# A change to a kernel

A Trainium2 kernel in raw Bass. Each change is traced through the code before it is run; then its result is given, and at the end why.

## The inputs

From the reference program:

~~~python
kernel_name = 'mk_prb_d1_jaxref_r8_591e25'
~~~

The reference program's inputs, by name, type and shape:

~~~text
L0_attn_x: float32 [8, 256, 128]
L0_attn_WQ: float32 [16, 8, 128]
L0_attn_WK: float32 [16, 8, 128]
L0_attn_WV: float32 [16, 8, 128]
L0_attn_WO: float32 [128, 128]
L0_attn_gamma: float32 [128]
L0_attn_beta: float32 [128]
L0_ffn_expert_tokens: float32 [8, 128]
L0_ffn_W1: float32 [8, 128, 512]
L0_ffn_b1: float32 [8, 512]
L0_ffn_W2: float32 [8, 512, 512]
L0_ffn_b2: float32 [8, 512]
L0_ffn_W3: float32 [8, 512, 128]
L0_ffn_b3: float32 [8, 128]
~~~

## The kernel

This version passes the check below.

~~~python
import numpy as np
import concourse.bass as bass
from concourse import mybir
F32 = mybir.dt.float32
F32R = mybir.dt.float32r
BF16 = mybir.dt.bfloat16
I32 = mybir.dt.int32
U32 = mybir.dt.uint32
ALU = mybir.AluOpType
ACT = mybir.ActivationFunctionType
AX = mybir.AxisListType
NTOK, D, HID, NEXP = 2048, 128, 512, 8
NTT = NTOK // 128
NB, SEQ, NHEAD = 8, 256, 16
NT = 39
NTP = 40
LATE = 3
C_ID, C_MASK, C_BLK, C_CEN = 0, 128, 256, 384
C_TAB = 512
C_P = 1536
C_IT = 1537
C_K = 1577
C_L = 1593
C_G = 1657
C_REP = 1661
C_N = 2173
B_IO, B_TRI, B_ONE, B_LM = 0, 128, 256, 384
B_N = 448
def constants():
    c = np.zeros((128, C_N), np.float32)
    p = np.arange(128)
    c[:, C_ID:C_ID + 128] = np.eye(128)
    c[:, C_MASK:C_MASK + 128] = p[None, :] >= p[:, None]
    same = (p[:, None] // 8) == (p[None, :] // 8)
    c[:, C_BLK:C_BLK + 128] = same
    c[:, C_CEN:C_CEN + 128] = np.eye(128) - same / 8.0
    ex = np.arange(0, 8, 2, dtype=np.float32) / np.float32(8)
    angle = np.power(np.float32(10.0), np.float32(-4.0) * ex).astype(np.float32)
    pos = np.arange(SEQ, dtype=np.float32)
    ang = (pos[None, :] * angle[(p % 8) // 2][:, None]).astype(np.float32).astype(np.float64)
    sgn = np.where(p % 2 == 0, -1.0, 1.0)[:, None]
    g = (1.0 - 2.0 ** (-5.0 - (p // 8)))[:, None]
    up, down = g ** pos[None, :], g ** -pos[None, :].astype(np.float64)
    for n, t in enumerate((np.cos(ang) * up, np.sin(ang) * sgn * up, np.cos(ang) * down, np.sin(ang) * sgn * down)):
        c[:, C_TAB + 256 * n:C_TAB + 256 * (n + 1)] = t
    c[:, C_P] = p
    c[:, C_IT:C_IT + NTP] = np.arange(NTP)
    c[:, C_K:C_K + 16] = 128 * np.arange(16)
    c[:, C_G:C_G + 4] = (p[:, None] // 32) == np.arange(4)[None, :]
    e = np.arange(8)
    c[:, C_L:C_L + 64] = (e[None, :] < e[:, None]).reshape(1, 64)
    m, part, u = p // 32, (p // 8) % 4, p % 8
    for n, use in enumerate((part < 2, part >= 2, part % 2 == 0, part % 2 == 1)):
        c[:, C_REP + 128 * n:C_REP + 128 * (n + 1)] = ((p[:, None] % 32) == (8 * m + u)[None, :]) & use[None, :]
    b = np.zeros((128, B_N), np.float32)
    b[:, B_IO:B_IO + 128] = p[None, :]
    b[:, B_TRI:B_TRI + 128] = p[:, None] < p[None, :]
    b[:, B_ONE:B_ONE + 128] = 1
    b[:, B_LM:B_LM + 64] = (e[None, :] < e[:, None]).reshape(1, 64)
    return c, b
class Queue:
    def __init__(self, sem):
        self.sem, self.n, self.ops = sem, 0, []
    def __call__(self, fn, *needs, sig=True):
        self.ops.append((fn, [x for x in needs if x is not None], sig))
        if sig:
            self.n += 1
            return (self.sem, self.n)
    def dma(self, fn, done, *needs):
        self.ops.append((fn, [x for x in needs if x is not None], done.sem))
        done.n += 16
        return (done.sem, done.n)
    def emit(self, eng):
        seen = {}
        for fn, needs, sig in self.ops:
            for sem, value in (x for n in needs for x in (n if isinstance(n, list) else [n])):
                if seen.get(sem.name, 0) < value:
                    eng.wait_ge(sem, value)
                    seen[sem.name] = value
            ins = fn()
            if sig is True:
                ins.then_inc(self.sem, 1)
            elif sig is not False:
                ins.then_inc(sig, 16)
class DmaSem:
    def __init__(self, sem):
        self.sem, self.n = sem, 0
def moe_retention_kernel(nc, x, wqkv, wvo, gb, etokT, w1, w2, w3, b1t, b23, cf, cb, out):
    def at(name, cols, dt, off, parts=128):
        return nc.alloc_sbuf_tensor_at(name, [parts, cols], dt, offset=off)
    R0 = 16512
    W2H, W2L = R0, R0 + 65536
    W1O, W3O = R0 + 131072, R0 + 147456
    B2O, B3O = R0 + 163840, R0 + 180224
    F0 = R0 + 184320
    w2h = at("w2h", 8 * 2048, F32R, W2H)
    w2l = at("w2l", 8 * 2048, F32R, W2L)
    w1s = at("w1s", 8 * 512, F32, W1O)
    w3s = at("w3s", 8 * 512, F32, W3O)
    b2s = at("b2s", 8 * 512, F32, B2O)
    b3s = at("b3s", 8 * 128, F32, B3O)
    o = F0
    ident = at("ident", 128, F32, o); o += 512
    gidx = at("gidx", NTP, U32, o); o += 160
    sidx = at("sidx", NTP, U32, o); o += 160
    ex = at("ex", NTP, F32, o); o += 160
    exi = at("exi", NTP, I32, o); o += 160
    b1s = at("b1s", 32, F32, o); o += 128
    stg = [at(f"stg{i}", 512, F32, o + 2048 * i) for i in range(4)]; o += 8192
    G0 = o
    xg = [at(f"xg{i}", 128, F32, (o if i < 2 else G0 - 4096 - 1024) + 512 * i) for i in range(4)]; o += 1024
    xf = [at(f"xf{i}", 128, F32, o + 512 * i) for i in range(2)]; o += 1024
    w1c = at("w1c", 512, F32, o); o += 2048
    g1 = at("g1", 512, F32, o); o += 2048
    h1h = at("h1h", 512, F32R, o); o += 2048
    h1l = at("h1l", 512, F32R, o); o += 2048
    g2 = at("g2", 512, F32, o); o += 2048
    h2t = [at(f"h2t{i}", 512, F32, o + 2048 * i) for i in range(2)]; o += 4096
    ys = [at(f"ys{i}", 128, F32, o + 512 * i) for i in range(2)]; o += 1024
    assert o <= 229368
    o = G0
    cs = at("cs", 384, F32, o); o += 1536
    small = at("small", C_REP - C_P, F32, o); o += 512
    cbs = at("cbs", B_N, BF16, o); o += 896
    wq = at("wq", 512, F32, o); o += 2048
    wv = at("wv", 256, F32, o); o += 1024
    gbt = at("gbt", 2, F32, o); o += 32
    et = at("et", 8, F32, o); o += 32
    xr = at("xr", 256, F32, o); o += 1024
    vs = at("vs", 128, F32, o); o += 512
    rt = at("rt", 256, F32, o); o += 1024
    sq = at("sq", 256, F32, o); o += 1024
    rn = at("rn", 256, F32, o); o += 1024
    ob = at("ob", 256, F32, o); o += 1024
    qh = at("qh", 256, F32R, o); o += 1024
    ql = at("ql", 256, F32R, o); o += 1024
    vr = at("vr", 32, F32, o); o += 128
    qr = [at("qr0", 256, F32, o), at("qr1", 256, F32, o + 1024)]; o += 2048
    kr = [at("kr0", 256, F32, o), at("kr1", 256, F32, o + 1024)]; o += 2048
    st = at("st", 96, F32, o); o += 384
    mv = at("mv", 32, F32, o); o += 128
    rstd = at("rstd", 16, F32, o); o += 64
    eps = at("eps", 1, F32, o); o += 32
    assert o <= 229368, o
    A0 = W2H + 40960
    B0 = W2L + 40960
    C0, D0, E0 = W1O + 10240, B2O, W3O + 10240
    o = A0
    oh = [at(f"oh{i}", 128, BF16, o + 256 * i) for i in range(8)]; o += 2048
    bt = at("bt", 16 * NTP, BF16, o); o += 1280
    s1 = at("s1", 128, F32, A0)
    cm = at("cm", 128, F32, A0 + 512)
    sc = at("sc", 128, F32, A0 + 1024)
    s0 = at("s0", 128, F32, A0 + 1536)
    msk = at("msk", 128, BF16, A0 + 2048)
    ne = at("ne", 8, F32, A0 + 2304)
    ce = at("ce", 8, F32, A0 + 2336)
    be = at("be", 8, F32, A0 + 2368)
    dst = at("dst", 32, F32, A0 + 2400)
    dsi = at("dsi", 32, I32, A0 + 2528)
    dhi = at("dhi", 32, I32, A0 + 2656)
    dlo = at("dlo", 32, I32, A0 + 2784)
    dtf = at("dtf", 32, F32, o); o += 128
    dpf = at("dpf", 32, F32, o); o += 128
    tbh = at("tbh", 2 * NTP, F32, o); o += 320
    tbg = at("tbg", NTP, F32, o); o += 160
    tbe = at("tbe", NTP, F32, o - 480 - 256)
    assert o <= A0 + 4096
    xnt = at("xnt", 2048, F32, A0 + 4096)
    pt = [at(f"pt{i}", 512, F32, A0 + 12288 + 2048 * i) for i in range(6)]
    qx = at("qx", 4096, F32R, B0)
    xn = at("xn", 2048, F32, B0)
    kst = [at(f"kst{i}", 1024, F32R, B0 + 16384 + 4096 * i) for i in range(2)]
    gt = at("gt", 1024, BF16, B0 + 20480)
    eq = at("eq", 1024, BF16, B0 + 22528)
    vm = [at(f"vm{i}", 640, F32, C0 + 2560 * i) for i in range(2)]
    kt = at("kt", 128, F32, C0 + 5120)
    smt = at("smt", 128, F32, C0 + 5632)
    tab = at("tab", 1024, F32, D0)
    tmp = at("tmp", 512, F32, E0)
    repf = at("repf", 512, F32, A0 + 12288 + 10240)
    repm = at("repm", 2048, F32R, D0 + 4096)
    kh = at("kh", 256, F32R, E0 + 4096)
    kl = at("kl", 256, F32R, E0 + 5120)
    ps = [nc.alloc_psum_tensor(f"ps{i}", [128, 512], F32) for i in range(8)]
    xnd = nc.dram_tensor("xnd", (NTOK, D), F32, kind="Internal").ap()
    cmask, cblk, ccen = (cs[:, 128 * i:128 * i + 128] for i in range(3))
    pcol = small[:, C_P - C_P:C_P - C_P + 1]
    iot = small[:, C_IT - C_P:C_IT - C_P + NTP]
    grp = lambda g: small[:, C_G - C_P + g:C_G - C_P + g + 1]
    k128 = small[:, C_K - C_P:C_K - C_P + 16]
    lm8 = small[:, C_L - C_P:C_L - C_P + 64]
    b_io, b_tri, b_one = (cbs[:, 128 * i:128 * i + 128] for i in range(3))
    b_lm = cbs[:, B_LM:B_LM + 64]
    S = lambda name: nc.alloc_semaphore(name)
    pe, act, dve, pool, sp = (Queue(S(f"q_{n}")) for n in ("pe", "act", "dve", "pool", "sp"))
    d_const, d_x, d_xn = DmaSem(S("d_const")), DmaSem(S("d_x")), DmaSem(S("d_xn"))
    d_bias, d_w13, d_b2 = DmaSem(S("d_bias")), DmaSem(S("d_w13")), DmaSem(S("d_b2"))
    d_xr = DmaSem(S("d_xr"))
    d_stg = [DmaSem(S(f"d_stg{i}")) for i in range(4)]
    d_g = [DmaSem(S(f"d_g{i}")) for i in range(4)]
    d_s = DmaSem(S("d_s"))
    V, A, G, T = nc.vector, nc.scalar, nc.gpsimd, nc.tensor
    r3 = lambda ap, a, b: ap.rearrange("p (a b) -> p a b", a=a, b=b)
    xt = x.rearrange("(t p) d -> p t d", p=128)
    xv = xn[:].rearrange("p (t d) -> p t d", d=128)
    d_x4 = [DmaSem(S(f"d_x{i}")) for i in range(4)]
    e_x = []
    for i in range(4):
        e_x.append(sp.dma(lambda i=i: nc.sync.dma_start(xv[:, 4 * i:4 * i + 4, :], xt[:, 4 * i:4 * i + 4, :]), d_x4[i]))
    for dst_, src_ in ((ident[:], cf[:, 0:128]), (cs[:], cf[:, 128:512]), (small[:], cf[:, C_P:C_REP]),
                       (tmp[:, 0:B_N], cb), (et[:], etokT), (wq[:], wqkv), (wv[:], wvo), (gbt[:], gb),
                       (tab[:], cf[:, C_TAB:C_TAB + 1024]), (repf[:], cf[:, C_REP:C_N])):
        e_c = act.dma(lambda a=dst_, b=src_: nc.scalar.dma_start(a, b), d_const)
    for c in range(2):
        e_vz = pool(lambda c=c: G.memset(vm[c][:], 0.0))
    act.dma(lambda: nc.scalar.dma_start(b1s[:], b1t), d_bias)
    e_b = act.dma(lambda: nc.scalar.dma_start(b3s[:], b23[:, 4096:5120].partition_broadcast(128)), d_bias)
    def load13(es, *needs):
        act.dma(lambda: nc.scalar.dma_start(w1s[:].rearrange("p (e k) -> p e k", e=8)[:, es],
                                            w1[es].rearrange("e p k -> p e k")), d_w13, *needs)
        return act.dma(lambda: nc.scalar.dma_start(
            w3s[:].rearrange("p (e c k) -> p e c k", e=8, c=4)[:, es].rearrange("p e c k -> p (e c) k"),
            w3[es].rearrange("e (c p) k -> p (e c) k", p=128)), d_w13, *needs)
    e_w13 = load13(slice(0, 8 - LATE))
    w2src = w2.rearrange("e (c p) k -> e c p k", p=128)
    pieces = []
    for e in range(8):
        for c in range(4):
            pieces.append((w2src[e, c], w2h[:, e * 2048 + c * 512:][:, 0:512], w2l[:, e * 2048 + c * 512:][:, 0:512]))
    last_lo = [None] * 4
    staged = [0]
    w_done = {}
    EARLY = 4 * (8 - LATE)
    def stage(after=()):
        i = staged[0]
        staged[0] += 1
        src, hi, lo = pieces[i]
        b = i % 4
        ld = sp.dma(lambda: nc.sync.dma_start(stg[b][:], src), d_stg[b], last_lo[b])
        h = act(lambda: A.copy(hi, stg[b][:]), ld, *after)
        w_done["h"] = h
        if i >= EARLY and i % 3:
            last_lo[b] = dve(lambda: V.tensor_tensor(lo, stg[b][:], hi, ALU.subtract), h)
            w_done["v"] = last_lo[b]
        else:
            last_lo[b] = pool(lambda: G.tensor_tensor(lo, stg[b][:], hi, ALU.subtract), h)
            w_done["p"] = last_lo[b]
    e_eps = dve(lambda: V.memset(eps[:], 1e-5))
    for t in range(16):
        e = dve(lambda t=t: V.bn_stats(st[:, 6 * t:6 * t + 6], xn[:, 128 * t:128 * t + 128]), e_x[t // 4])
    for t in range(16):
        e = dve(lambda t=t: V.bn_aggr(mv[:, 2 * t:2 * t + 2], st[:, 6 * t:6 * t + 6]), e)
    mvv = mv[:].rearrange("p (t k) -> p t k", k=2)
    e = act(lambda: A.activation(rstd[:], mvv[:, :, 1], ACT.Sqrt, bias=eps[:]), e)
    e = dve(lambda: V.reciprocal(rstd[:], rstd[:]), e)
    e_xn = []
    for t in range(16):
        e_xn.append(dve(lambda t=t: V.tensor_scalar(xn[:, 128 * t:128 * t + 128], xn[:, 128 * t:128 * t + 128],
                                                  mv[:, 2 * t:2 * t + 1], rstd[:, t:t + 1], ALU.subtract, ALU.mult), e))
    e_cb = dve(lambda: V.tensor_copy(cbs[:], tmp[:, 0:B_N]), e_c)
    e_st = sp.dma(lambda: nc.sync.dma_start(xnd.rearrange("(t p) d -> p t d", p=128), xv), d_xn, e_xn[15])
    psd = ps[6][:, 256:392]
    e_xt = []
    for g in range(5):
        for t in range(4 * g, 4 * g + 4 if g < 4 else 0):
            e = e_tr = pe(lambda t=t, g=g: T.transpose(ps[g][:, 128 * (t % 4):128 * (t % 4) + 128],
                                                xn[:, 128 * t:128 * t + 128], ident[:]), e_xn[t], e_c)
        if g < 4:
            e_xt.append(act(lambda g=g: A.copy(xnt[:, 512 * g:512 * g + 512], ps[g][:]), e))
        for t in range(4 * g - 4 if g else 0, 4 * g):
            e_sc = pe(lambda t=t: T.matmul(psd[:, 8 * t:8 * t + 8], xnt[:, 128 * t:128 * t + 128], et[:],
                                           start=True, stop=True, skip_group_check=True), e_xt[g - 1])
    for g in range(4):
        e_rep = pool(lambda g=g: G.tensor_scalar(r3(repm[:], 4, 512)[:, :, 128 * g:128 * g + 128], r3(repf[:], 4, 128),
                                                 grp(g), None, ALU.mult), e_c)
    e_qz = pool(lambda: G.memset(qx[:].bitcast(F32), 0.0), e_st, e_tr)
    e_b3 = pool(lambda: G.tensor_scalar(b3s[:], b3s[:], 0.5, None, ALU.mult), e_b)
    state = {}
    def dispatch():
        def step(fn, *needs):
            state["e"] = dve(fn, state.get("e"), *needs)
        scv = r3(sc[:], 16, 8)
        s_oth = scv.unsqueeze(2).to_broadcast([128, 16, 8, 8])
        s_own = scv.unsqueeze(3).to_broadcast([128, 16, 8, 8])
        four = lambda a: a.rearrange("p (t e f) -> p t e f", t=16, e=8)
        step(lambda: V.tensor_copy(sc[:], psd[:, 0:128]), e_sc, e_st)
        step(lambda: V.tensor_tensor(four(gt[:]), s_oth, s_own, ALU.is_gt))
        yield
        step(lambda: V.tensor_tensor(four(eq[:]), s_oth, s_own, ALU.is_equal))
        yield
        step(lambda: V.tensor_tensor(r3(eq[:], 16, 64), r3(eq[:], 16, 64),
                                     b_lm.unsqueeze(1).to_broadcast([128, 16, 64]), ALU.mult), e_cb)
        step(lambda: V.tensor_tensor(gt[:], gt[:], eq[:], ALU.add))
        yield
        step(lambda: V.tensor_reduce(s0[:], r3(gt[:], 128, 8), AX.X, ALU.add))
        R["gt"] = state["e"]
        step(lambda: V.tensor_scalar(msk[:], s0[:], 2.0, None, ALU.is_lt))
        e_m = state["e"]
        mv3 = r3(msk[:], 16, 8)
        pe(lambda: T.matmul(psd[:, 0:128], b_tri, msk[:], start=True, stop=False, skip_group_check=True), e_m, sig=False)
        for t in range(16):
            e_p = pe(lambda t=t: T.matmul(
                r3(psd[:, 8 * (t + 1):136], 16 - t, 8), b_one,
                mv3[:, t:t + 1, :].to_broadcast([128, 16 - t, 8]), start=False, stop=(t == 15), skip_group_check=True))
        yield
        step(lambda: V.tensor_copy(ne[:], psd[:, 128:136]), e_p)
        step(lambda: V.tensor_tensor(r3(cm[:], 8, 16), ne[:].unsqueeze(2).to_broadcast([128, 8, 16]),
                                     k128.unsqueeze(1).to_broadcast([128, 8, 16]), ALU.is_gt))
        step(lambda: V.tensor_reduce(ce[:], r3(cm[:], 8, 16), AX.X, ALU.add))
        step(lambda: V.tensor_tensor(r3(cm[:, 0:64], 8, 8), ce[:].unsqueeze(1).to_broadcast([128, 8, 8]),
                                     r3(lm8, 8, 8), ALU.mult))
        step(lambda: V.tensor_reduce(be[:], r3(cm[:, 0:64], 8, 8), AX.X, ALU.add))
        step(lambda: V.scalar_tensor_tensor(r3(s0[:], 16, 8), be[:].unsqueeze(1).to_broadcast([128, 16, 8]), 128.0,
                                            r3(psd[:, 0:128], 16, 8), ALU.mult, ALU.add))
        R["psd"] = state["e"]
        yield
        step(lambda: V.scalar_tensor_tensor(s1[:], s0[:], 1.0, msk[:], ALU.add, ALU.mult))
        step(lambda: V.tensor_reduce(dst[:, 0:16], r3(s1[:], 16, 8), AX.X, ALU.max))
        step(lambda: V.tensor_scalar(dst[:, 0:16], dst[:, 0:16], -1.0, None, ALU.add))
        step(lambda: V.scalar_tensor_tensor(s1[:], s0[:], -8192.0, msk[:], ALU.add, ALU.mult))
        step(lambda: V.tensor_reduce(dst[:, 16:32], r3(s1[:], 16, 8), AX.X, ALU.min))
        step(lambda: V.tensor_scalar(dst[:, 16:32], dst[:, 16:32], 8192.0, None, ALU.add))
        step(lambda: V.tensor_copy(dsi[:], dst[:]))
        step(lambda: V.tensor_scalar(dhi[:], dsi[:], 7, None, ALU.logical_shift_right))
        step(lambda: V.tensor_scalar(dlo[:], dsi[:], 127, None, ALU.bitwise_and))
        step(lambda: V.tensor_copy(dtf[:], dhi[:]))
        step(lambda: V.tensor_copy(dpf[:], dlo[:]))
        step(lambda: V.memset(ex[:], 0.0))
        for e_ in range(1, 8):
            step(lambda e_=e_: V.scalar_tensor_tensor(ex[:], iot, be[:, e_:e_ + 1], ex[:], ALU.is_ge, ALU.add))
        step(lambda: V.tensor_copy(exi[:], ex[:]))
        yield
        e0, used = state["e"], None
        bt3 = bt[:].rearrange("p (i k c) -> p i k c", i=8, k=2)
        for j in range(4):
            i8 = slice(8 * j, 8 * j + 8)
            t1 = iot[:, 8 * (j % 2) + 1:8 * (j % 2) + 9]
            e = dve(lambda i8=i8: V.tensor_tensor(bt3[:, :, 1, :], iot.unsqueeze(1).to_broadcast([128, 8, NTP]),
                                                  dtf[:, i8].unsqueeze(2).to_broadcast([128, 8, NTP]), ALU.is_equal),
                    e0, used)
            dve(lambda t1=t1: V.tensor_tensor(bt3[:, :, 0, :], bt3[:, :, 1, :],
                                              t1.unsqueeze(2).to_broadcast([128, 8, NTP]), ALU.mult), e)
            e = dve(lambda: V.tensor_scalar(bt3[:, :, 1, :], bt3[:, :, 1, :], pcol, None, ALU.mult), e)
            for i in range(8 * j, 8 * j + 8):
                e_oh = pool(lambda i=i: G.tensor_scalar(oh[i % 8][:], b_io, dpf[:, i:i + 1], None, ALU.is_equal),
                            used, e0)
            yield
            for i in range(8 * j, 8 * j + 8):
                used = pe(lambda i=i: T.matmul(r3(psd[:, 0:2 * NTP], 2, NTP), oh[i % 8][:], bt3[:, i % 8],
                                               start=(i % 8 == 0), stop=(i % 8 == 7),
                                               skip_group_check=True), e, e_oh, R.get("rt"))
            if j == 0:
                R["psd"] = dve(lambda: V.tensor_copy(tbh[:], psd[:, 0:2 * NTP]), used)
            else:
                R["psd"] = dve(lambda: V.tensor_tensor(tbh[:], tbh[:], psd[:, 0:2 * NTP], ALU.add), used, R["psd"])
        state["e"] = R["psd"]
        step(lambda: V.tensor_scalar(tbg[:], tbh[:, 0:NTP], -1.0, 0.0, ALU.add, ALU.max))
        step(lambda: V.scalar_tensor_tensor(tbg[:], tbg[:], 128.0, tbh[:, NTP:2 * NTP], ALU.mult, ALU.add))
        step(lambda: V.tensor_copy(gidx[:], tbg[:]))
        step(lambda: V.tensor_scalar(tbe[:], tbh[:, 0:NTP], 0.0, 4096.0, ALU.is_equal, ALU.mult))
        step(lambda: V.tensor_tensor(tbe[:], tbe[:], tbg[:], ALU.add))
        step(lambda: V.tensor_copy(sidx[:], tbe[:]))
        yield
    disp = dispatch()
    ov = out.rearrange("(b c p) d -> b p c d", p=128, c=2)
    xrv = x.rearrange("(b c p) d -> b p c d", p=128, c=2)
    mm = lambda o_, l, r, s=True, p=True: T.matmul(o_, l, r, start=s, stop=p, skip_group_check=True)
    R = {}
    d_ob = DmaSem(S("d_ob"))
    tabv = {0: tab[:, 0:512], 1: tab[:, 512:1024]}
    def proj(b, n):
        xs = xnt[:, 256 * b:256 * b + 256]
        for k in range(2):
            e = pe(lambda k=k: mm(ps[n][:, 256 * k:256 * k + 256], wq[:, 256 * n + 128 * k:256 * n + 128 * k + 128], xs),
                   R.get(("qx", 0, b - 1)) if n == 0 else R.get(("kst", 0, b - 1)), e_xt[b // 2], e_c)
        dstb = (qr, kr)[n][b % 2]
        hi, lo = ((qh, ql), (kh, kl))[n]
        e = dve(lambda: V.tensor_tensor(tmp[:], ps[n][:], tabv[n], ALU.mult), e, e_cb, R.get("tmp"))
        R["tmp"] = R["rot", n, b] = dve(lambda: V.tensor_tensor(dstb[:], tmp[:, 0:256], tmp[:, 256:512], ALU.add), e,
                                        R.get(("cross", b - 2)), R.get(("kt", b - 2)))
        e = act(lambda: A.copy(hi[:], dstb[:]), R["tmp"], R.get(("rep", n, b - 1)))
        R["lo", n, b] = pool(lambda: G.tensor_tensor(lo[:], dstb[:], hi[:], ALU.subtract), e, R.get(("rep", n, b - 1)))
    def stack(b, n):
        hi, lo = ((qh, ql), (kh, kl))[n]
        bank = ((ps[0], ps[5]), (ps[1], ps[0]))[n]
        free = (R["kst", 1, b], R.get(("qx", 1, b - 1))) if n == 0 else (R["rot", 1, b], R["rot", 0, b])
        for g in range(4):
            cols = slice(256 * (g // 2), 256 * (g // 2) + 256)
            for k, (src, s_) in enumerate(((hi, True), (lo, False))):
                w = repm[:, 1024 * n + 512 * k + 128 * g:1024 * n + 512 * k + 128 * g + 128]
                e = pe(lambda g=g, src=src, s_=s_, w=w, cols=cols: mm(bank[g % 2][:, cols], w, src[:], s_, not s_),
                       R["lo", n, b], free[g % 2], e_rep)
            R["rep", n, g, b] = R["rep", n, b] = e
    def unstack_k(b):
        for i, bank, eng, copy in ((0, ps[1], act, A.copy), (1, ps[0], dve, V.tensor_copy)):
            R["kst", i, b] = eng(lambda i=i, bank=bank, copy=copy: copy(
                kst[b % 2][:].rearrange("p (j i c) -> p j i c", j=2, i=2)[:, :, i, :], r3(bank[:], 2, 256)),
                                 R["rep", 1, 2 + i, b], R.get(("sc", b - 2)), R.get("gt"))
    def unstack_q(b, i):
        qv = qx[:].rearrange("p (j i m c) -> p j i m c", j=2, i=2, m=4)
        R["qx", i, b] = []
        for eng, copy, ms in ((act, A.copy, (0, 1)), (dve, V.tensor_copy, (2, 3))):
            for m in ms:
                rows = slice(32 * m, 32 * m + 32)
                e = eng(lambda m=m, rows=rows, copy=copy: copy(
                    qv[rows, :, i, m, :], r3(ps[(0, 5)[i]][rows, :], 2, 256)),
                    R["rep", 0, 2 + i, b], R.get(("sc", b - 1)), e_qz)
            R["qx", i, b].append(e)
    def projv(b):
        for c in range(2):
            R["v", b] = pe(lambda c=c: mm(ps[2][:, 128 * c:128 * c + 128],
                                          xnt[:, 256 * b + 128 * c:256 * b + 128 * c + 128], wv[:, 0:128]),
                           R.get(("smt", b - 1)), R.get(("vm", b - 1)))
    def unpackv(b):
        for c in range(2):
            R["vm", b] = act(lambda c=c: A.copy(
                vm[c][:].rearrange("p (g m u) -> p g m u", g=4, m=4)[:, :, :, 0:8],
                ps[2][:, 128 * c:128 * c + 128].rearrange("p (g m u) -> p g m u", g=4, m=4)),
                R["v", b], R.get(("av", b - 1)), e_vz)
        R["vs", b] = act(lambda: A.copy(vs[:], ps[2][:, 0:128]), R["v", b], R.get(("s", b - 1)))
    def ktrans(b):
        e = pe(lambda: T.transpose(ps[2][:, 256:384], kr[b % 2][:, 0:128], ident[:]), R["rot", 1, b], R["vs", b])
        R["kt", b] = act(lambda: A.copy(kt[:], ps[2][:, 256:384]), e, R.get(("s", b - 1)))
    def smat(b):
        R["s", b] = pe(lambda: mm(ps[2][:, 384:512], kt[:], vs[:]), R["kt", b])
        R["smt", b] = dve(lambda: V.tensor_tensor(smt[:], ps[2][:, 384:512], cblk, ALU.mult), R["s", b],
                          R.get(("cross", b - 1)))
    def score(b, i):
        c, g = divmod(i, 4)
        n = 8 * b + i
        bank, p = 3 + n % 2, pt[n % 6]
        qv = qx[:].rearrange("p (g m c i) -> p g m c i", g=4, m=4, c=2)
        R["sc", b] = pe(lambda: mm(r3(ps[bank][:], 4, 128), kst[b % 2][:, 256 * g + 128 * c:256 * g + 128 * c + 128],
                                   qv[:, g, :, c, :]),
                        R["qx", g % 2, b], R["kst", g % 2, b], R.get(("evac", n - 2)))
        if g == 3 or i == 2:
            e = R["evac", n] = act(lambda: A.copy(p[:], ps[bank][:]), R["sc", b], R.get(("avn", n - 6)), e_rep)
            R["p", n] = pool(lambda: G.affine_select(out=r3(p[:], 4, 128), in_=r3(p[:], 4, 128),
                                                     compare_op=ALU.is_ge, fill=0.0, base=0,
                                                     pattern=[[0, 4], [1, 128]], channel_multiplier=-1), e)
        else:
            R["p", n] = R["evac", n] = dve(lambda: V.tensor_tensor(
                r3(p[:], 4, 128), r3(ps[bank][:], 4, 128), cmask.unsqueeze(1).to_broadcast([128, 4, 128]), ALU.mult),
                R["sc", b], R.get(("avn", n - 6)), e_rep)
    def cross(b):
        R["cross", b] = pe(lambda: mm(ps[6][:, 128:256], smt[:], qr[b % 2][:, 128:256], True, False), R["smt", b],
                           R.get(("rt", b - 1)))
    def av(b, c):
        for m in range(4):
            for g in range(4):
                n = 8 * b + 4 * c + g
                e = pe(lambda m=m, g=g, n=n: mm(ps[6][32 * g:32 * g + 32, 128 * c:128 * c + 128],
                                                vm[c][:, 160 * g + 32 * m:160 * g + 32 * m + 32],
                                                pt[n % 6][:, 128 * m:128 * m + 128], c == 0 and m == 0, m == 3),
                       R["p", n], R["vm", b], R.get(("rt", b - 1)), R.get("psd"))
                R["avn", n] = R["av", b] = e
    def evac(b):
        R["rt"] = R["rt", b] = act(lambda: A.copy(rt[:], ps[6][:, 0:256]), R["av", b], R.get(("cen", b - 1)))
    def centre(b):
        for c in range(2):
            e = pe(lambda c=c: mm(ps[7][:, 128 * c:128 * c + 128], rt[:, 128 * c:128 * c + 128], ccen),
                   R["rt", b], R.get(("base", b - 1)))
        R["cen", b] = e
        e = act(lambda: A.activation(sq[:], ps[7][:, 0:256], ACT.Square), e, R.get(("y", b - 1)))
        e = dve(lambda: V.tensor_reduce(vr[:], r3(sq[:], 32, 8), AX.X, ALU.add), e)
        e = act(lambda: A.activation(vr[:], vr[:], ACT.Sqrt, bias=eps[:], scale=0.125), e)
        e = dve(lambda: V.reciprocal(vr[:], vr[:]), e)
        R["rn", b] = dve(lambda: V.tensor_tensor(r3(rn[:], 32, 8), r3(ps[7][:, 0:256], 32, 8),
                                                 vr[:].unsqueeze(2).to_broadcast([128, 32, 8]), ALU.mult), e,
                         R.get(("back", b - 1)))
    def back(b):
        for c in range(2):
            R["back", b] = pe(lambda c=c: T.transpose(ps[7][:, 256 + 128 * c:384 + 128 * c],
                                                      rn[:, 128 * c:128 * c + 128], ident[:]),
                              R["rn", b], R.get(("an", b - 1)))
        R["an", b] = act(lambda: A.activation(sq[:], ps[7][:, 256:512], ACT.Identity, bias=gbt[:, 1:2],
                                              scale=gbt[:, 0:1]), R["back", b])
    def wout(b):
        ld = sp.dma(lambda: nc.sync.dma_start(xr[:].rearrange("p (c d) -> p c d", c=2), xrv[b]), d_xr, R.get(("base", b - 1)))
        for c in range(2):
            R["y", b] = pe(lambda c=c: mm(ps[7][:, 128 * c:128 * c + 128], sq[:, 128 * c:128 * c + 128],
                                          wv[:, 128:256]), R["an", b])
        R["base", b] = dve(lambda: V.tensor_tensor(ob[:], ps[7][:, 0:256], xr[:], ALU.add), R["y", b], ld,
                           R.get(("ost", b - 1)))
        R["ost", b] = sp.dma(lambda: nc.sync.dma_start(ov[b], ob[:].rearrange("p (c d) -> p c d", c=2)),
                             d_ob, R["base", b])
    proj(0, 1)
    proj(0, 0)
    next(disp)
    stack(0, 1)
    unstack_k(0)
    stack(0, 0)
    unstack_q(0, 0)
    unstack_q(0, 1)
    next(disp)
    projv(0)
    unpackv(0)
    for b in range(NB):
        more = b + 1 < NB
        score(b, 0)
        if more:
            proj(b + 1, 1)
        score(b, 1)
        if b:
            centre(b - 1)
        ktrans(b)
        for _ in range(1 if b else 3):
            next(disp, None)
        score(b, 2)
        if more:
            proj(b + 1, 0)
        score(b, 3)
        smat(b)
        if b == 0:
            next(disp)
        score(b, 4)
        av(b, 0)
        if more:
            stack(b + 1, 1)
            unstack_k(b + 1)
        score(b, 5)
        if b:
            back(b - 1)
        score(b, 6)
        cross(b)
        score(b, 7)
        if more:
            stack(b + 1, 0)
            unstack_q(b + 1, 0)
            unstack_q(b + 1, 1)
            projv(b + 1)
        if b == NB - 2:
            e_b2 = act.dma(lambda: nc.scalar.dma_start(b2s[:], b23[:, 0:4096].partition_broadcast(128)), d_b2,
                           R["rep", 0, b + 1], R["rot", 0, b + 1])
        if b:
            wout(b - 1)
        av(b, 1)
        evac(b)
        if more:
            unpackv(b + 1)
        for _ in range(3):
            if staged[0] < EARLY:
                stage()
    for _ in disp:
        pass
    late = [R["av", NB - 1], R["sc", NB - 1], R["cross", NB - 1], R["p", 8 * NB - 1], state["e"]]
    stage(late)
    centre(NB - 1)
    stage(late)
    back(NB - 1)
    stage(late)
    wout(NB - 1)
    while staged[0] < 32:
        stage(late)
    attn_end = [R["y", NB - 1], R["base", NB - 1], R["rn", NB - 1], R["ost", NB - 1], R["p", 8 * NB - 1], state["e"]]
    e_w13b = load13(slice(8 - LATE, 8), *late)
    weights = [w_done["v"], w_done["p"], e_b2]
    X = {}
    regs, vregs = {}, {}
    def gather(t):
        X["g", t] = pool.dma(lambda: nc.gpsimd.indirect_dma_start(
            xg[t % 4][:], None, xnd, bass.IndirectOffsetOnAxis(ap=gidx[:, t:t + 1], axis=0)),
            d_g[t % 4], X.get(("xT", t - 4)), state["e"], e_st, *attn_end, *(weights if t == 2 else []))
    def xtrans(t):
        X["xT", t] = pe(lambda: T.transpose(ps[5][:, 0:128], xg[t % 4][:], ident[:]), X["g", t], X.get(("x", t - 1)))
        X["x", t] = act(lambda: A.copy(xf[t % 2][:], ps[5][:, 0:128]), X["xT", t], X.get(("L1", t - 2)))
    def loadreg(t):
        regs[t] = nc.tensor.value_load(exi[0:1, t:t + 1], min_val=0, max_val=7)
    def fetch(t):
        def copy():
            vregs[t] = nc.vector.value_load(exi[0:1, t:t + 1], min_val=0, max_val=7)
            return V.tensor_copy(w1c[:], w1s[:, bass.ds(vregs[t] * 512, 512)])
        X["w1", t] = dve(copy, X.get(("L1", t - 1)), e_w13b, state["e"], *attn_end)
    def layer1(t):
        def piece(c):
            if c == 0 and t < 2:
                loadreg(t)
            return mm(ps[0][:, 128 * c:128 * c + 128], w1c[:, 128 * c:128 * c + 128], xf[t % 2][:])
        for c in range(4):
            X["L1", t] = pe(lambda c=c: piece(c), X["x", t], X.get(("b1", t - 1)), X["w1", t], *attn_end)
        X["b1", t] = dve(lambda: V.tensor_tensor(
            r3(g1[:], 4, 128), r3(ps[0][:], 4, 128),
            b1s[:, bass.ds(vregs[t] * 4, 4)].unsqueeze(2).to_broadcast([128, 4, 128]), ALU.add),
            X["L1", t], X.get(("h1l", t - 1)), e_b, *attn_end)
        if t + 1 < NT:
            fetch(t + 1)
        X["g1", t] = act(lambda: A.activation(g1[:], g1[:], ACT.Gelu), X["b1", t])
    def high(t):
        X["h1h", t] = act(lambda: A.copy(h1h[:], g1[:]), X["g1", t], X.get(("L2", t - 1)))
    def low(t):
        X["h1l", t] = dve(lambda: V.tensor_tensor(h1l[:], g1[:], h1h[:], ALU.subtract), X["h1h", t], X.get(("L2", t - 1)))
    def layer2(t):
        bank = ps[2]
        def rhs(w, c):
            return w[:, bass.ds(regs[t] * 2048 + 512 * c, 512)]
        for c in range(4):
            cc = slice(128 * c, 128 * c + 128)
            pe(lambda c=c, cc=cc: mm(bank[:], h1h[:, cc], rhs(w2l, c), c == 0, False), X["h1l", t],
               X.get(("b2", t - 1)), *weights, sig=False)
            pe(lambda c=c, cc=cc: mm(bank[:], h1l[:, cc], rhs(w2h, c), False, False), sig=False)
            X["L2", t] = pe(lambda c=c, cc=cc: mm(bank[:], h1h[:, cc], rhs(w2h, c), False, c == 3))
            if c == 1 and t + 2 < NT:
                pe(lambda: loadreg(t + 2), sig=False)
        if t + 1 < NT:
            high(t + 1)
        X["b2", t] = dve(lambda: V.tensor_tensor(g2[:], bank[:], b2s[:, bass.ds(vregs[t] * 512, 512)], ALU.add),
                         X["L2", t], X.get(("T2", t - 1)), e_b2)
        X["g2", t] = act(lambda: A.activation(g2[:], g2[:], ACT.Gelu), X["b2", t])
        if t + 1 < NT:
            low(t + 1)
    def trans2(t):
        for c in range(4):
            X["T2", t] = pe(lambda c=c: T.transpose(ps[3][:, 128 * c:128 * c + 128], g2[:, 128 * c:128 * c + 128],
                                                    ident[:]), X["g2", t], X.get(("h2", t - 1)))
        X["h2", t] = act(lambda: A.copy(h2t[t % 2][:], ps[3][:]), X["T2", t], X.get(("L3", t - 2)))
    def layer3(t):
        bank = ps[4][:, 0:128]
        def rhs(c):
            return w3s[:, bass.ds(regs[t] * 512 + 128 * c, 128)]
        for c in range(4):
            X["L3", t] = pe(lambda c=c: mm(bank, h2t[t % 2][:, 128 * c:128 * c + 128], rhs(c), c == 0, c == 3),
                            X["h2", t], X.get(("ys", t - 1)))
        X["ys", t] = dve(lambda: V.scalar_tensor_tensor(ys[t % 2][:], bank, 0.5, b3s[:, bass.ds(vregs[t] * 128, 128)],
                                                        ALU.mult, ALU.add), X["L3", t], X.get(("add", t - 2)), e_b3)
    def scatter(t):
        X["add", t] = pool.dma(lambda: nc.gpsimd.indirect_dma_start(
            out, bass.IndirectOffsetOnAxis(ap=sidx[:, t:t + 1], axis=0), ys[t % 2][:], None,
            bounds_check=NTOK - 1, oob_is_err=False, compute_op=ALU.add),
            d_s, X["ys", t], X.get(("add", t - 1)), *attn_end)
    gather(0)
    gather(1)
    fetch(0)
    xtrans(0)
    layer1(0)
    gather(2)
    gather(3)
    high(0)
    low(0)
    xtrans(1)
    layer1(1)
    xtrans(2)
    for t in range(NT):
        if t + 4 < NT:
            gather(t + 4)
        layer2(t)
        if t + 3 < NT:
            xtrans(t + 3)
        if t:
            layer3(t - 1)
            scatter(t - 1)
        if t + 2 < NT:
            layer1(t + 2)
        trans2(t)
    layer3(NT - 1)
    scatter(NT - 1)
    pool.ops.append((lambda: None, [X["add", NT - 1]], False))
    with nc.Block() as block:
        @block.sync
        def _(eng):
            sp.emit(eng)
        @block.scalar
        def _(eng):
            act.emit(eng)
        @block.vector
        def _(eng):
            dve.emit(eng)
        @block.gpsimd
        def _(eng):
            pool.emit(eng)
        @block.tensor
        def _(eng):
            pe.emit(eng)
def kernel(**inputs):
    import concourse.bacc as bacc
    from concourse.bass_utils import run_bass_kernel_spmd
    a = {k: np.asarray(v) for k, v in inputs.items()}
    swap = np.arange(128) ^ 1
    wqT = a["L0_attn_WQ"].reshape(128, 128).T
    wkT = a["L0_attn_WK"].reshape(128, 128).T
    wvT = a["L0_attn_WV"].reshape(128, 128).T
    cf, cb = constants()
    arrays = {
        "x": a["L0_attn_x"].reshape(NTOK, D),
        "wqkv": np.concatenate([wqT, wqT[:, swap], wkT, wkT[:, swap]], axis=1),
        "wvo": np.concatenate([wvT, a["L0_attn_WO"]], axis=1),
        "gb": np.stack([a["L0_attn_gamma"], a["L0_attn_beta"]], axis=1),
        "etokT": a["L0_ffn_expert_tokens"].T,
        "w1": a["L0_ffn_W1"], "w2": a["L0_ffn_W2"], "w3": a["L0_ffn_W3"],
        "b1t": a["L0_ffn_b1"].reshape(8, 4, 128).transpose(2, 0, 1).reshape(128, 32),
        "b23": np.concatenate([a["L0_ffn_b2"].reshape(1, 4096), a["L0_ffn_b3"].reshape(1, 1024)], axis=1),
        "cf": cf, "cb": cb,
    }
    arrays = {k: np.ascontiguousarray(v) for k, v in arrays.items()}
    nc = bacc.Bacc("TRN2", target_bir_lowering=False, num_devices=1)
    aps = {k: nc.dram_tensor(f"in_{k}", v.shape, mybir.dt.from_np(v.dtype), kind="ExternalInput").ap()
           for k, v in arrays.items()}
    out = nc.dram_tensor("out_0", (NTOK, D), F32, kind="ExternalOutput").ap()
    moe_retention_kernel(nc, *aps.values(), out)
    r = run_bass_kernel_spmd(nc, [{f"in_{k}": v for k, v in arrays.items()}], core_ids=[0])
    return r.results[0]["out_0"].reshape(8, 256, 128)
~~~

## The check

Each version is built for the chip and then run in the instruction-level simulator with its race detector on. The run must end, and the outputs must be finite and agree with the reference within bounds. A version can fail by a data race, a semaphore race, a deadlock, NaN or inf, wrong values, a read of memory that it has not written, or a refusal by the build. The simulator fills memory that was never written with NaN and refuses most reads of bytes that still belong to an earlier tile.

## Change 1, to the kernel above

~~~diff
--- before.py
+++ after.py
@@ -232,20 +232,25 @@
     staged = [0]
     w_done = {}
     EARLY = 4 * (8 - LATE)
+    def load(i):
+        loaded.append(sp.dma(lambda: nc.sync.dma_start(stg[i % 4][:], pieces[i][0]), d_stg[i % 4], last_lo[i % 4]))
     def stage(after=()):
         i = staged[0]
         staged[0] += 1
         src, hi, lo = pieces[i]
         b = i % 4
-        ld = sp.dma(lambda: nc.sync.dma_start(stg[b][:], src), d_stg[b], last_lo[b])
-        h = act(lambda: A.copy(hi, stg[b][:]), ld, *after)
-        w_done["h"] = h
+        h = act(lambda: A.copy(hi, stg[b][:]), loaded[i], *after)
         if i >= EARLY and i % 3:
             last_lo[b] = dve(lambda: V.tensor_tensor(lo, stg[b][:], hi, ALU.subtract), h)
             w_done["v"] = last_lo[b]
         else:
             last_lo[b] = pool(lambda: G.tensor_tensor(lo, stg[b][:], hi, ALU.subtract), h)
             w_done["p"] = last_lo[b]
+        if i + 4 < len(pieces):
+            load(i + 4)
+    loaded = []
+    for i in range(4):
+        load(i)
     e_eps = dve(lambda: V.memset(eps[:], 1e-5))
     for t in range(16):
         e = dve(lambda t=t: V.bn_stats(st[:, 6 * t:6 * t + 6], xn[:, 128 * t:128 * t + 128]), e_x[t // 4])
@@ -343,7 +348,9 @@
                                               t1.unsqueeze(2).to_broadcast([128, 8, NTP]), ALU.mult), e)
             e = dve(lambda: V.tensor_scalar(bt3[:, :, 1, :], bt3[:, :, 1, :], pcol, None, ALU.mult), e)
             for i in range(8 * j, 8 * j + 8):
-                e_oh = pool(lambda i=i: G.tensor_scalar(oh[i % 8][:], b_io, dpf[:, i:i + 1], None, ALU.is_equal),
+                if i % 8 == 4:
+                    yield
+                e_oh = dve(lambda i=i: V.tensor_scalar(oh[i % 8][:], b_io, dpf[:, i:i + 1], None, ALU.is_equal),
                             used, e0)
             yield
             for i in range(8 * j, 8 * j + 8):
@@ -445,7 +452,7 @@
                 R["sc", b], R.get(("avn", n - 6)), e_rep)
     def cross(b):
         R["cross", b] = pe(lambda: mm(ps[6][:, 128:256], smt[:], qr[b % 2][:, 128:256], True, False), R["smt", b],
-                           R.get(("rt", b - 1)))
+                           R.get(("rt", b - 1)), R.get("psd"))
     def av(b, c):
         for m in range(4):
             for g in range(4):
@@ -512,6 +519,8 @@
             proj(b + 1, 0)
         score(b, 3)
         smat(b)
+        if staged[0] < EARLY:
+            stage()
         if b == 0:
             next(disp)
         score(b, 4)
@@ -520,9 +529,13 @@
             stack(b + 1, 1)
             unstack_k(b + 1)
         score(b, 5)
+        if staged[0] < EARLY:
+            stage()
         if b:
             back(b - 1)
         score(b, 6)
+        if b:
+            next(disp, None)
         cross(b)
         score(b, 7)
         if more:
@@ -539,9 +552,8 @@
         evac(b)
         if more:
             unpackv(b + 1)
-        for _ in range(3):
-            if staged[0] < EARLY:
-                stage()
+        if staged[0] < EARLY:
+            stage()
     for _ in disp:
         pass
     late = [R["av", NB - 1], R["sc", NB - 1], R["cross", NB - 1], R["p", 8 * NB - 1], state["e"]]
~~~

### Trace

1. The hunks in order.
(a) `load(i)` is new and issues the stg DMA on sp. `stage` now waits `loaded[i]`, drops `w_done["h"]`, and ends with `load(i + 4)`. Four loads are queued before `e_eps`. Touched: stg[0..3], d_stg[0..3], last_lo.
(b) The one-hot build moves from `pool` to `dve`, with a new `yield` at `i % 8 == 4`. Touched: oh[0..7], b_io, dpf.
(c) `cross` gains the need `R.get("psd")`, on ps[6].
(d) One `stage()` after `smat(b)`.
(e) One `stage()` after `score(b, 5)`.
(f) `next(disp, None)` before `cross(b)` for b ≥ 1.
(g) The triple stage loop at the end of an iteration becomes one stage.

2. Names and closures in (a). `loaded` is assigned after the definition of `stage`, but before any call to `load` or `stage`. The DMA lambda captures `i` as a parameter of `load`, so each call has its own value. `w_done["h"]` has no reader: `weights = [w_done["v"], w_done["p"], e_b2]`. Nothing is left undefined.

3. Can a load overwrite stg before its readers are done? First trips: loads 0..3 fill stg[0..3] with no need, and each d_stg reaches 16. Stage 0 waits d_stg[0] ≥ 16, ACT copies into `hi`, and Pool subtracts after `h`. `last_lo[0]` is set, and only then is load(4) queued with that need. Middle trip: stage 17 uses buffer 1 and waits loaded[17], which is 16·5 = 80. Its subtract is on Pool because 17 < 20, and load(21) waits for it. Last trips: stage 27 queues load(31); stages 28..31 queue none because `i + 4 < len(pieces)` fails. Since lo waits h, both readers have finished before the refill.

4. Can a wait on d_stg be met by other increments? The DMA page warns about two DMAs in flight on one semaphore. Load i+4 is issued only after lo of piece i, which follows h, which waited for the full count of load i. At most one DMA is therefore in flight per semaphore.

5. Does the early prefetch hit bytes used by attention? stg occupies the 8192 bytes just below G0, and the attention buffers start at G0 and above. The other aliases of that range are xg[2] and xg[3], at G0 − 4096 and G0 − 3584, inside stg[2]. Gather(2) needs `weights`, whose last entries are piece 31 (31 % 3 = 1, dve) and piece 30 (30 % 3 = 0, pool). Piece 30 is the last in stg[2]. Gather(3) follows in the same Pool stream after that wait. Prefetching pieces 20..23 during attention touches only stg, not the w2h tail where A0 lies; their `hi` copies still wait `late`.

6. Does the number of early stages still reach 20 without passing it? There are three guarded stages per iteration: 18 after b = 5, then two in b = 6 make 20, and the third is refused by `staged[0] < EARLY`. Pieces 0..19 fill 20·2048 = 40960 bytes, exactly up to A0 and B0. Neither working area is entered by the moved stages.

7. Can the sp stream block itself? load(i+4) holds sp until lo of piece i finishes, with later xr loads and ost stores behind it. Every need is an event already queued when its user is queued. Load(24) needs lo 20, a DVE operation queued after `h`, whose `late` needs come earlier still. `wout(7)` then queues its xr load after load(26), which needs lo 22; lo 22 stands ahead of base(7) on DVE. All edges point backwards in the construction order, so no cycle can form.

8. Hunk (b), legality. `V.tensor_scalar(oh[i % 8][:], b_io, dpf[:, i:i + 1], None, ALU.is_equal)` has bf16 input and output in SBUF and an fp32 [128,1] scalar. The scalar-operand section of the Trainium skill's "VectorE: DVE Perf Modes" allows such a per-partition operand at its own dtype. All operands start at partition 0, so the quadrant hazard does not arise. Values 0..127 are exact in bf16, so equality gives the same ones and zeros.

9. Hunk (b), ordering. Does DVE still wait for itself? The same skill page warns that a DVE read after a DVE write needs a semaphore. The needs `used, e0` are kept: e0 is the last step of the dpf chain, so dpf is complete. oh aliases s1, cm, sc and s0, all read earlier in that chain. For j ≥ 1, `used` is the last matmul of the previous group, which read oh. The PE needs `e, e_oh`; e_oh now carries a later DVE count than `e`, and covers oh 0..7 as well as both bt3 halves. b_io comes from `e_cb`, which S3's mask step already waited for on this engine.

10. Where do the generator's pieces land with the extra yields? Before the loop: gt, then eq. b = 0: three calls at ktrans reach the end of the `R["psd"]` step, and the call after smat builds `ex`. b = 1: bt3 with oh 0..3 at ktrans, oh 4..7 before cross. b = 2: the matmuls of j = 0 plus bt3 of j = 1 at ktrans, the rest of oh before cross. b = 3 does j = 1, b = 4 does j = 2, b = 5 does j = 3 and the tables, all at ktrans. The generator ends in time for `late`, which reads `state["e"]`.

11. ps[6] holds psd in columns 256:392 beside cross and av. Could a `start` of a psd group clear the bits of an open accumulation? The PSUM page of the Trainium skill says such a flag clears the whole bank on the written quadrants. The open span runs from `cross(b)` to the end of `av(b, 1)`. Both disp calls lie before `cross(b)`, and the matmul pieces lie before `av(b, 0)`. TensorE matmuls go in program order, so nothing falls into the span. av(b,0) is complete, and cleared bits leave its data.

12. Collisions of two engines in ps[6]: psd matmuls wait `R.get("rt")`, the ACT read by evac(b−1). The DVE read into tbh is `R["psd"]`, needed by av and now by cross. The next psd group waits a DVE count later than that read. No unordered pair remains; the new need on cross only tightens the order.

13. Did Pool lose a wait that later Pool work relied on? affine_select names its own evac, lo names its own h or rep event, and gather names `state["e"]`, `e_st` and `attn_end`. w1c overlaps cbs, but `fetch` waits `state["e"]`, after the DVE reads of b_io. The dropped blocks carried nothing else.

14. Weighing: no fault was found. The riskiest access is the refill of stg by `load(i + 4)`, closed by the need `last_lo[i % 4]`. Next is the DVE oh write, closed by `used, e0`. The forecast is that the version ends and matches the reference.

Verdict before the run: it passes the check (chance of passing: 94 in 100).

### Result

The version passed the check.

## Why change 1 passed

A near version failed with a data race:

~~~text
PsumBankConflict: PSUM bank conflict (core 0): DVE READ(ps6) and the earlier PE WRITE(ps6) both use PSUM bank 6, partitions 0-31, and nothing orders them: the earlier instruction is PE instruction #186 and engine DVE is only synchronized with PE instructions through #185.
Prior Instruction I-3876 :  PE Matmult out=[dt.float32@ps6_set+128:[[512, 128], [1, 128]]] in=[dt.float32@qr1_97_set+128:[[256, 128], [1, 128]], dt.float32@smt_146_set:[[128, 128], [1, 128]]] start_tensor_calc=True stop_tensor_calc=False tile_size=(128, 128) tile_position=(0, 0)  update:S[q_pe]++1
[cut]
~~~

From that version to this one:

~~~diff
--- before.py
+++ after.py
@@ -453,5 +453,5 @@
     def cross(b):
         R["cross", b] = pe(lambda: mm(ps[6][:, 128:256], smt[:], qr[b % 2][:, 128:256], True, False), R["smt", b],
-                           R.get(("rt", b - 1)))
+                           R.get(("rt", b - 1)), R.get("psd"))
     def av(b, c):
         for m in range(4):
@@ -535,5 +535,6 @@
             back(b - 1)
         score(b, 6)
-        next(disp, None)
+        if b:
+            next(disp, None)
         cross(b)
         score(b, 7)
~~~

The fragile spot is bank ps[6], shared by the dispatch matmuls (`psd`), their DVE read into `tbh`, and `cross`.

In the near version `next(disp, None)` also ran at b = 0. That shifted the generator by one piece. At b = 1 the call just before `cross(b)` then issued the j = 0 matmuls and queued `V.tensor_copy(tbh[:], psd[:, 0:2 * NTP])`. The next PE instruction was `cross`, which did not wait for that read, and `av(1, 0)` with its `R.get("psd")` was already behind it.

The message fits. The PE write has `qr1` as input, so b is odd. DVE was synchronized only through PE #185, and the write is #186. The printed part of the message does not name the DVE instruction; it is likely the `tbh` copy. The columns are disjoint (128:256 against 256:336), but the PSUM page forbids two engines in one bank and quadrant at once.

With `if b:`, the call before `cross` only builds one-hot tiles (or, at the end, finishes the generator). The matmuls come at `ktrans`, so `av(b, 0)` makes PE wait for the read before `cross`. The added `R.get("psd")` on `cross` orders the pair directly. By the code either edit alone would order this pair; neither alone was shown run. The kernel before the change had all dispatch calls ahead of `av(b, 0)`.

On a chip. No chip run of this version is shown, and a pass in the simulator leaves that open.

The trace in hindsight. Steps 10 to 12 decided it: the placement of the generator's pieces, then the ps[6] order. No step's conclusion is false. Step 5 words one point too broadly: attention buffers such as `pt`, `qx`, `vm` and `tab` lie below G0, in the weight and b2 regions, but all of them end below stg. Recounted: loaded[17] is the fifth load of its buffer, 80; 20 early pieces end at 40960 bytes; the j = 0 matmuls fall at b = 2. Step 12 credits `av` and `cross` together; with this placement `av(b, 0)` already carries the wait, so the need on `cross` is redundant, as "only tightens the order" allows. Step 14 ranked the stg refill as riskiest, while the near version broke at ps[6], which step 12 had closed. The pass settles the simulator's view of the refill and of the one-hot move.

To carry over. When generator pieces that issue PSUM matmuls and their evacuation are moved between other PE work, recount which piece lands at each call, and check that the next PE write to that bank waits for the DVE read, even for disjoint columns.
